# A change to a kernel

A Trainium2 kernel in Tile for eight cores. Each change is traced through the code before it is run; then its result is given, and at the end why.

## The inputs

From the reference program:

~~~python
kernel_name = 'mk_decoder_postln_d1_seqx_r8_268561'
~~~

The reference program's inputs, by name, type and shape, before any split over the cores:

~~~text
x: bfloat16 [16, 128, 256]
ctx_2048: bfloat16 [16, 128, 256]
L0_attn_Wq: bfloat16 [256, 256]
L0_attn_bq: bfloat16 [256]
L0_attn_Wk: bfloat16 [64, 256]
L0_attn_bk: bfloat16 [64]
L0_attn_Wv: bfloat16 [64, 256]
L0_attn_bv: bfloat16 [64]
L0_attn_Wo: bfloat16 [256, 256]
L0_attn_bo: bfloat16 [256]
L0_attn_q_gain: bfloat16 [16]
L0_xattn_time_decay: bfloat16 [256]
L0_xattn_time_first: bfloat16 [256]
L0_ffn_up_weight: bfloat16 [1024, 256]
L0_ffn_down_weight: bfloat16 [256, 1024]
L0_ffn_up_scale: bfloat16 [1024]
L0_ffn_down_scale: bfloat16 [256]
L0_ffn_output_scale: bfloat16 [1]
~~~

## The kernel

This version passes the check below.

~~~python
import numpy as np
import ml_dtypes
from concourse import mybir
from concourse.replica_groups import get_cc_xor_peer_info
BF = mybir.dt.bfloat16
F32 = mybir.dt.float32
ALU = mybir.AluOpType
ACTF = mybir.ActivationFunctionType
AX = mybir.AxisListType
BIG = -1.0e30
NEG = -1.0e38
BOUND_BITS = 0x41400000
def input_shard_spec():
    s = ("core_a", "core_b", "hbm")
    return {"x": (s, None, None), "ctx_2048": (s, None, None)}
def _consts():
    bf = ml_dtypes.bfloat16
    p = np.arange(128)
    inv = 1.0 / 10000.0 ** (np.arange(0, 16, 2, dtype=np.float32) / 16)
    fr = np.outer(p.astype(np.float32), inv).astype(np.float32)
    cos, sin = np.cos(fr), np.sin(fr)
    rope = np.zeros((128, 2, 20, 16), np.float32)
    rope[:, 0, :, :8] = cos[:, None]
    rope[:, 0, :, 8:] = cos[:, None]
    rope[:, 1, :, :8] = sin[:, None]
    rope[:, 1, :, 8:] = -sin[:, None]
    rope[:, :, 16:20] *= 4.0
    r = np.arange(64)
    im = np.zeros((128, 256), np.float32)
    im[:, 0:128] = np.eye(128)
    im[:, 128:192] = (p[:, None] % 64) == r[None]
    im[:, 192:256] = np.where((p[:, None] % 64) > r[None], BIG, 0.0)
    sel = np.zeros((8, 12, 128), np.float32)
    for pp in range(2):
        for gp in range(2):
            sel[pp * 4 + 2 * gp, pp * 2 + gp, 0:64] = 1.0
            sel[pp * 4 + 2 * gp + 1, pp * 2 + gp, 64:128] = 1.0
        for g in range(4):
            sel[pp * 4 + g, 4 + pp * 4 + g, :] = 1.0
    return {
        "im": im.astype(bf),
        "rope": rope.reshape(128, 640).astype(bf),
        "sel": sel.reshape(8, 1536).astype(bf),
    }
def kernel(tc, ins, outs):
    nc = tc.nc
    out = outs[0]
    cst = {k: nc.inline_tensor(v, name="c_" + k) for k, v in _consts().items()}
    V, S, G, T = nc.vector, nc.scalar, nc.gpsimd, nc.tensor
    ld, la, lg = nc.sync.dma_start, nc.scalar.dma_start, nc.gpsimd.dma_start
    inp = {k: v[:] for k, v in ins.items()}
    with tc.sbuf_pool(name="cp", bufs=1) as cp, tc.sbuf_pool(name="wk", bufs=2) as wk, \
            tc.psum_pool(name="ps", bufs=2) as ps, tc.manual_schedule():
        im = cp.tile([128, 256], BF, name="im")
        ident = im[:, 0:128]
        xt = cp.tile([128, 2, 256], BF, name="xt")
        ct = cp.tile([128, 2, 256], BF, name="ct")
        wq = cp.tile([128, 2, 256], BF, name="wq")
        wkv = cp.tile([128, 256], BF, name="wkv")
        wo = cp.tile([128, 2, 256], BF, name="wo")
        up = cp.tile([128, 8, 256], BF, name="up")
        dn = cp.tile([128, 2, 1024], BF, name="dn")
        rope = cp.tile([128, 2, 20, 16], BF, name="rope")
        sel = cp.tile([128, 12, 128], BF, name="sel")
        brow = cp.tile([128, 640], BF, name="brow")
        rows = cp.tile([4, 128], BF, name="rows")
        gain = cp.tile([128, 16], BF, name="gain")
        usb = cp.tile([128, 1024], BF, name="usb")
        dsb = cp.tile([128, 256], BF, name="dsb")
        osb = cp.tile([128, 1], BF, name="osb")
        chk = cp.tile([1, 272], BF, name="chk")
        big = cp.tile([1, 1], F32, name="big")
        tk = [cp.tile([128, 1088], BF, name=f"tk{b}") for b in range(2)]
        warm = cp.tile([128, 512], BF, name="warm")
        V.memset(warm[:], 0.0)
        V.memset(brow[:], 0.0)
        def spin(n, cols=512):
            pw = ps.tile([128, 512], F32, tag="sc", name="pw")
            for i in range(n):
                T.matmul(pw[:, 0:cols], lhsT=warm[:, 0:128], rhs=warm[:, 0:cols], start=True, stop=True)
        spin(6)
        ld(out=xt[:], in_=inp["x"].rearrange("b p d -> p b d"))
        la(out=wq[:], in_=inp["L0_attn_Wq"].rearrange("(t p) d -> p t d", p=128))
        lg(out=wkv[64:128, :], in_=inp["L0_attn_Wv"])
        ld(out=im[:], in_=cst["im"][:])
        ld(out=chk[:, 0:16], in_=inp["L0_attn_q_gain"].unsqueeze(0))
        ld(out=chk[:, 16:272], in_=inp["L0_xattn_time_first"].unsqueeze(0))
        la(out=wkv[0:64, :], in_=inp["L0_attn_Wk"])
        lg(out=brow[0:1, 256:320], in_=inp["L0_attn_bk"].unsqueeze(0))
        lg(out=brow[0:1, 320:384], in_=inp["L0_attn_bv"].unsqueeze(0))
        ld(out=brow[0:1, 0:256], in_=inp["L0_attn_bq"].unsqueeze(0))
        S.preload_act_table_set("natural_log_exp_and_others")
        ld(out=rope[:].rearrange("p a h d -> p (a h d)"), in_=cst["rope"][:])
        ld(out=gain[:], in_=inp["L0_attn_q_gain"].partition_broadcast(128))
        ld(out=wo[:], in_=inp["L0_attn_Wo"].rearrange("(t p) d -> p t d", p=128))
        ld(out=up[:], in_=inp["L0_ffn_up_weight"].rearrange("(t p) d -> p t d", p=128))
        ld(out=usb[:], in_=inp["L0_ffn_up_scale"].partition_broadcast(128))
        ld(out=dn[:], in_=inp["L0_ffn_down_weight"].rearrange("(t p) d -> p t d", p=128))
        ld(out=ct[:], in_=inp["ctx_2048"].rearrange("b p d -> p b d"))
        ld(out=dsb[:], in_=inp["L0_ffn_down_scale"].partition_broadcast(128))
        ones = cp.tile([128, 128], BF, name="ones")
        V.memset(ones[:], 1.0)
        eps = cp.tile([128, 2], F32, name="eps")
        V.memset(eps[:, 0:1], 16 * 1.1920929e-07)
        V.memset(eps[:, 1:2], 1e-5)
        nm = [cp.tile([128, 2, 128], BF, name=f"nm{b}") for b in range(2)]
        ka = [cp.tile([128, 4, 64], BF, name=f"ka{b}") for b in range(2)]
        kb = [cp.tile([128, 4, 128], BF, name=f"kb{b}") for b in range(2)]
        va = [cp.tile([128, 2, 2, 17], BF, name=f"va{b}") for b in range(2)]
        vb = [cp.tile([128, 4, 17], BF, name=f"vb{b}") for b in range(2)]
        V.memset(sel[:], 0.0)
        lg(out=sel[0:8].rearrange("p a k -> p (a k)"), in_=cst["sel"][:])
        for b in range(2):
            V.memset(nm[b][:], 0.0)
            V.memset(tk[b][:, 512:1088], 0.0)
            V.memset(kb[b][64:128, :, 0:64], 0.0)
            V.memset(va[b][:], 0.0)
            V.memset(va[b][0:64, :, 0, 16:17], 1.0)
            V.memset(va[b][64:128, :, 1, 16:17], 1.0)
            V.memset(vb[b][:, :, 16:17], 1.0)
        xT = [cp.tile([128, 2, 192], BF, name=f"xT{b}") for b in range(2)]
        wT = cp.tile([128, 2, 384], BF, name="wT")
        for b in range(2):
            pt = ps.tile([128, 2, 128], BF, tag="tp", name="pt")
            for t in range(2):
                T.transpose(pt[:, t, :], xt[:, b, t * 128:(t + 1) * 128], ident)
            V.tensor_copy(out=xT[b][:, :, 64:192], in_=pt[:])
            V.tensor_copy(out=xT[b][:, :, 0:64], in_=pt[:, :, 0:64])
        V.tensor_reduce(out=big[:], in_=chk[:], axis=AX.X, op=ALU.max, apply_absolute_value=True)
        for t in range(2):
            pt = ps.tile([128, 384], BF, tag=("sc", "st")[t], name="pt")
            for e in range(2):
                T.transpose(pt[:, e * 128:(e + 1) * 128], wq[:, e, t * 128:(t + 1) * 128], ident)
            T.transpose(pt[:, 256:384], wkv[:, t * 128:(t + 1) * 128], ident)
            S.copy(out=wT[:, t, :], in_=pt[:])
        for b in range(2):
            for c in range(2):
                V.tensor_copy(out=tk[b][:, c * 512:c * 512 + 512].rearrange("p (j x) -> p j x", x=128)[:, :, 64:128],
                              in_=im[:, 128 + c * 64:192 + c * 64].unsqueeze(1).to_broadcast([128, 4, 64]))
        for c in range(2):
            V.tensor_mul(out=rope[:, c, 0:16, :], in0=rope[:, c, 0:16, :],
                         in1=gain[:].unsqueeze(2).to_broadcast([128, 16, 16]))
        qkb = [cp.tile([128, 20, 16], BF, name=f"qkb{b}") for b in range(2)]
        pqs = []
        def project():
            pqs.clear()
            for b in range(2):
                pq = ps.tile([128, 320], F32, tag="acc", name="pq")
                T.matmul(pq[:], lhsT=xT[b][:, 0, 64:192], rhs=wT[:, 0, 0:320], start=True, stop=False)
                T.matmul(pq[:], lhsT=xT[b][:, 1, 64:192], rhs=wT[:, 1, 0:320], start=False, stop=False)
                T.matmul(pq[:], lhsT=ones[:], rhs=brow[:, 0:320], start=False, stop=True)
                pqs.append(pq)
        def project_v():
            pv = ps.tile([128, 2, 2, 64], F32, tag="st", name="pv")
            for b in range(2):
                for h, lo in enumerate((64, 0)):
                    for t in range(2):
                        T.matmul(pv[:, b, h, :], lhsT=xT[b][:, t, lo:lo + 128], rhs=wT[:, t, 320:384], start=(t == 0), stop=False)
                    T.matmul(pv[:, b, h, :], lhsT=ones[:], rhs=brow[:, 320:384], start=False, stop=True)
            pqs.append(pv)
        def head_norm(b):
            pq = pqs[b]
            sq = wk.tile([128, 320], F32, name="sq")
            ss = wk.tile([128, 20], F32, name="ss")
            rr = wk.tile([128, 20], F32, name="rr")
            t1 = wk.tile([128, 20, 16], BF, name="t1")
            t2 = wk.tile([128, 20, 16], BF, name="t2")
            (S.copy if b else V.tensor_copy)(out=qkb[b][:].rearrange("p h d -> p (h d)"), in_=pq[:])
            yield
            S.activation(out=sq[:], in_=qkb[b][:].rearrange("p h d -> p (h d)"), func=ACTF.Square)
            G.tensor_mul(out=t2[:, :, 0:8], in0=qkb[b][:, :, 8:16], in1=rope[:, 1, :, 0:8])
            G.tensor_mul(out=t2[:, :, 8:16], in0=qkb[b][:, :, 0:8], in1=rope[:, 1, :, 8:16])
            yield
            for part in range(2):
                if part == 0:
                    V.tensor_mul(out=t1[:], in0=qkb[b][:], in1=rope[:, 0])
                else:
                    V.tensor_reduce(out=ss[:], in_=sq[:].rearrange("p (h d) -> p h d", d=16), axis=AX.X, op=ALU.add)
                    S.activation(out=rr[:], in_=ss[:], func=ACTF.Ln, bias=eps[:, 0:1])
                    S.activation(out=rr[:], in_=rr[:], func=ACTF.Exp, scale=-0.5)
                yield
            V.tensor_add(out=t1[:], in0=t1[:], in1=t2[:])
            yield
            V.tensor_mul(
                out=tk[b][:, 512:1088].rearrange("p (g x) -> p g x", x=144)[:, :, 0:16],
                in0=t1[:, 16:20, :],
                in1=rr[:, 16:20].unsqueeze(2).to_broadcast([128, 4, 16]))
            yield
            V.tensor_mul(
                out=tk[b][:, 0:512].rearrange("p (j x) -> p j x", j=4)[:, :, 0:64]
                    .rearrange("p j (g d) -> p g j d", g=4),
                in0=t1[:, 0:16, :].rearrange("p (g j) d -> p g j d", g=4),
                in1=rr[:, 0:16].rearrange("p (g j) -> p g j", g=4).unsqueeze(3).to_broadcast([128, 4, 4, 16]))
            yield
        def v_copy(b):
            pv = pqs[2]
            cpy = S.copy
            cpy(out=vb[b][:, :, 0:16], in_=pv[:, b, 0].rearrange("p (g d) -> p g d", d=16))
            for i in range(2):
                cpy(out=va[b][i * 64:(i + 1) * 64, :, i, 0:16],
                    in_=pv[i * 64:(i + 1) * 64, b, 1].rearrange("p (a i d) -> p a i d", i=2, d=16)[:, :, i, :])
        qT = [cp.tile([128, 2, 4, 64], BF, name=f"qT{b}") for b in range(2)]
        def k_transpose(b):
            pk = ps.tile([128, 4, 128], BF, tag="tp", name="pk")
            for g in range(4):
                T.transpose(pk[:, g, :], tk[b][:, 512 + g * 128:640 + g * 128], ident)
            cpy = V.tensor_copy if b else S.copy
            cpy(out=ka[b][:], in_=pk[:, :, 0:64])
            cpy(out=kb[b][:, :, 64:128], in_=pk[:, :, 64:128])
            V.tensor_copy(out=kb[b][0:64, :, 0:64], in_=ka[b][0:64, :, :])
        def q_transpose(b):
            pj = ps.tile([128, 4, 128], BF, tag="tp", name="pj")
            for j in range(4):
                T.transpose(pj[:, j, :], tk[b][:, j * 128:(j + 1) * 128], ident)
            V.tensor_copy(out=qT[b][:].rearrange("p c j q -> p j c q"), in_=pj[:].rearrange("p j (c q) -> p j c q", c=2))
        def layernorm(src, dst, act):
            st = wk.tile([128, 6], F32, tag="st6", name="st")
            mv = wk.tile([128, 2], F32, tag="mv", name="mv")
            rs = wk.tile([128, 3], F32, tag="rs", name="rs")
            V.bn_stats(out=st[:], in_=src)
            V.bn_aggr(out=mv[:], in_=st[:])
            S.activation(out=rs[:, 0:1], in_=mv[:, 1:2], func=ACTF.Ln, bias=eps[:, 1:2])
            S.activation(out=rs[:, 0:1], in_=rs[:, 0:1], func=ACTF.Exp, scale=-0.5)
            yield
            if act:
                V.tensor_scalar_mul(out=rs[:, 1:2], in0=mv[:, 0:1], scalar1=-1.0)
                S.activation(out=rs[:, 2:3], in_=rs[:, 1:2], func=ACTF.Identity, scale=rs[:, 0:1])
                S.activation(out=dst, in_=src, func=ACTF.Identity, scale=rs[:, 0:1], bias=rs[:, 2:3])
            else:
                V.tensor_scalar(out=dst, in0=src, scalar1=mv[:, 0:1], scalar2=rs[:, 0:1],
                                op0=ALU.subtract, op1=ALU.mult)
        x1 = [cp.tile([128, 256], BF, name=f"x1{b}") for b in range(2)]
        woT = cp.tile([128, 2, 256], BF, name="woT")
        def attention(b):
            pa_ = ps.tile([128, 2, 4, 64], F32, tag="sc", name="pa_")
            for p in range(2):
                T.matmul(pa_[:, p], lhsT=qT[b][:, 0, 2 * p:2 * p + 2, :], rhs=ka[b][:], start=True, stop=True)
            V.tensor_reduce(out=nm[b][:, 0, 0:8].rearrange("p (a g) -> p a g", a=2), in_=pa_[:], axis=AX.X,
                            op=ALU.max, negate=True)
            yield
            pb0 = ps.tile([128, 4, 128], F32, tag="sc", name="pb0")
            T.matmul(pb0[:], lhsT=qT[b][:, 1, 0:2, :], rhs=kb[b][:], start=True, stop=True)
            V.tensor_reduce(out=nm[b][:, 1, 0:4], in_=pb0[:], axis=AX.X, op=ALU.max, negate=True)
            yield
            for part in ("sc", "st"):
                if part == "st":
                    pst = ps.tile([128, 2, 4, 64], F32, tag="st", name="pst")
                    for gp in range(2):
                        T.matmul(pst[:, gp], lhsT=ka[b][:, 2 * gp:2 * gp + 2, :], rhs=qT[b][:, 0],
                                 start=(gp == 0), stop=False)
                else:
                    pb1 = ps.tile([128, 4, 128], F32, tag="sc", name="pb1")
                    T.matmul(pb1[:], lhsT=qT[b][:, 1, 2:4, :], rhs=kb[b][:], start=True, stop=True)
                    V.tensor_reduce(out=nm[b][:, 1, 4:8], in_=pb1[:], axis=AX.X, op=ALU.max, negate=True)
                yield
            pm = ps.tile([128, 128], BF, tag="tp", name="pm")
            mt0 = wk.tile([128, 128], BF, tag="mt0", name="mt0")
            T.transpose(pm[:], nm[b][:, 0, :], ident)
            S.copy(out=mt0[:], in_=pm[:])
            psb = [ps.tile([128, 2, 4, 64], F32, tag="st", name="psb0")]
            for i in range(2):
                T.matmul(psb[0][:, i], lhsT=kb[b][:, i, :], rhs=qT[b][:, 1], start=(i == 0), stop=False)
            for gp in range(2):
                for p in range(2):
                    T.matmul(pst[:, gp, 2 * p:2 * p + 2, :], lhsT=sel[:, p * 2 + gp, :], rhs=mt0[:],
                             start=False, stop=(gp == 1 and p == 1))
            pe = wk.tile([128, 2, 4, 64], BF, tag="pea", name="pe")
            S.activation(out=pe[:], in_=pst[:], func=ACTF.Exp)
            yield
            pm = ps.tile([128, 128], BF, tag="tp", name="pm")
            mt1 = wk.tile([128, 128], BF, tag="mt1", name="mt1")
            T.transpose(pm[:], nm[b][:, 1, :], ident)
            S.copy(out=mt1[:], in_=pm[:])
            yield
            pes = []
            for gp in range(2):
                if gp:
                    psb.append(ps.tile([128, 2, 4, 64], F32, tag="st", name="psb1"))
                    for i in range(2):
                        T.matmul(psb[gp][:, i], lhsT=kb[b][:, 2 * gp + i, :], rhs=qT[b][:, 1], start=(i == 0), stop=False)
                for i in range(2):
                    for p in range(2):
                        T.matmul(psb[gp][:, i, 2 * p:2 * p + 2, :], lhsT=sel[:, 4 + p * 4 + 2 * gp + i, :], rhs=mt1[:],
                                 start=False, stop=(i == 1 and p == 1))
                pb = wk.tile([128, 2, 4, 64], BF, tag=f"peb{gp}", name="pb")
                S.activation(out=pb[:], in_=psb[gp][:], func=ACTF.Exp)
                pes.append(pb)
                yield
            yield from finish_attention(b, pe, pes)
        def finish_attention(b, pe, pes):
            po = ps.tile([128, 2, 2, 4, 17], F32, tag="acc", name="po")
            for gp in range(2):
                for p in range(2):
                    T.matmul(po[:, 0, p, 2 * gp:2 * gp + 2, :], lhsT=pe[:, gp, 2 * p:2 * p + 2, :],
                             rhs=va[b][:, gp], start=True, stop=True)
            for gp in range(2):
                for i in range(2):
                    for p in range(2):
                        T.matmul(po[:, 1, p, 2 * gp + i, :], lhsT=pes[gp][:, i, 2 * p:2 * p + 2, :],
                                 rhs=vb[b][:, 2 * gp + i, :], start=True, stop=True)
            pov = po[:].rearrange("q c p g d -> q (c p g) d")
            rec = wk.tile([128, 16], F32, name="rec")
            V.reciprocal(out=rec[:], in_=pov[:, :, 16])
            on = wk.tile([128, 2, 128], BF, name="on")
            V.tensor_mul(out=on[:].rearrange("q c (h d) -> q (c h) d", d=16), in0=pov[:, :, 0:16],
                         in1=rec[:].unsqueeze(2).to_broadcast([128, 16, 16]))
            yield
            pa = ps.tile([128, 256], F32, tag="acc", name="pa")
            T.matmul(pa[:], lhsT=ident, rhs=xt[:, b, :], start=True, stop=False)
            T.matmul(pa[:], lhsT=ones[:], rhs=brow[:, 384:640], start=False, stop=False)
            pt = ps.tile([128, 2, 128], BF, tag="tp", name="pt")
            for c in range(2):
                T.transpose(pt[:, :, c * 64:(c + 1) * 64], on[:, c, :], ident)
            oT = wk.tile([128, 2, 128], BF, name="oT")
            V.tensor_copy(out=oT[:], in_=pt[:])
            T.matmul(pa[:], lhsT=oT[:, 0, :], rhs=woT[:, 0, :], start=False, stop=False)
            T.matmul(pa[:], lhsT=oT[:, 1, :], rhs=woT[:, 1, :], start=False, stop=True)
            yield
            yield from layernorm(pa[:], x1[b][:], False)
            yield
        def bounded_attention(b):
            es = []
            for part in range(3):
                pst = ps.tile([128, 2, 4, 64], F32, tag="sc", name="pst")
                for i in range(2):
                    if part == 0:
                        T.matmul(pst[:, i], lhsT=ka[b][:, 2 * i:2 * i + 2, :], rhs=qT[b][:, 0], start=True, stop=True)
                    else:
                        T.matmul(pst[:, i], lhsT=kb[b][:, 2 * part - 2 + i, :], rhs=qT[b][:, 1], start=True, stop=True)
                pe = wk.tile([128, 2, 4, 64], BF, tag=f"fpe{part}", name="pe")
                S.activation(out=pe[:], in_=pst[:], func=ACTF.Exp)
                es.append(pe)
                yield
            yield from finish_attention(b, es[0], es[1:])
        upT = cp.tile([128, 2, 8, 128], BF, name="upT")
        dnT = cp.tile([128, 8, 256], BF, name="dnT")
        dsc = cp.tile([128, 256], BF, name="dsc")
        def prep_up():
            for t in range(2):
                for hh in range(2):
                    pt = ps.tile([128, 4, 128], BF, tag="st", name="pt")
                    for i in range(4):
                        T.transpose(pt[:, i, :], up[:, hh * 4 + i, t * 128:(t + 1) * 128], ident)
                    yield
                    sl = upT[:, t, hh * 4:hh * 4 + 4, :]
                    S.activation(out=sl, in_=pt[:], func=ACTF.Sign)
                    G.tensor_mul(out=sl, in0=sl, in1=usb[:, hh * 512:hh * 512 + 512].rearrange("p (a b) -> p a b", a=4))
                    yield
        def prep_dn():
            G.tensor_mul(out=dsc[:], in0=dsb[:], in1=osb[:].to_broadcast([128, 256]))
            for hh in range(4):
                pt = ps.tile([128, 2, 256], BF, tag="st", name="pt")
                for i in range(2):
                    for t in range(2):
                        h = hh * 2 + i
                        T.transpose(pt[:, i, t * 128:(t + 1) * 128], dn[:, t, h * 128:(h + 1) * 128], ident)
                yield
                sl = dnT[:, hh * 2:hh * 2 + 2, :]
                S.activation(out=sl, in_=pt[:], func=ACTF.Sign)
                G.tensor_mul(out=sl, in0=sl, in1=dsc[:].unsqueeze(1).to_broadcast([128, 2, 256]))
                yield
        ctT = [cp.tile([128, 2, 128], BF, name=f"ctT{b}") for b in range(2)]
        cols = cp.tile([128, 4], F32, name="cols")
        edec = cp.tile([128, 2], F32, name="edec")
        ccp = cp.tile([128, 2], F32, name="ccp")
        ccn = cp.tile([128, 2], F32, name="ccn")
        wneg = cp.tile([128, 2, 128], F32, name="wneg")
        G.memset(wneg[:], 0.0)
        wdec = cp.tile([128, 2, 130], F32, name="wdec")
        unr = cp.tile([128, 2], F32, name="unr")
        fdec = cp.tile([128, 2], F32, name="fdec")
        G.memset(wdec[:], 0.0)
        def prep_ct():
            for b in range(2):
                pt = ps.tile([128, 2, 128], BF, tag="tp", name="pt")
                for t in range(2):
                    T.transpose(pt[:, t, :], ct[:, b, t * 128:(t + 1) * 128], ident)
                V.tensor_copy(out=ctT[b][:], in_=pt[:])
        def clear():
            G.memset(every[1][:, 1:, :], 0.0)
        def prep_decay():
            pt = ps.tile([128, 4], BF, tag="tp", name="pt")
            T.transpose(pt[:], rows[:], ident[0:4, 0:4])
            S.copy(out=cols[:], in_=pt[:])
            S.activation(out=edec[:], in_=cols[:, 0:2], func=ACTF.Exp)
            G.tensor_sub(out=ccp[:], in0=edec[:], in1=cols[:, 2:4])
            G.tensor_sub(out=ccn[:], in0=cols[:, 2:4], in1=edec[:])
            for t in range(2):
                G.tensor_scalar(out=wneg[:, t, :], in0=wneg[:, t, :], scalar1=edec[:, t:t + 1], scalar2=-1.0,
                                op0=ALU.add, op1=ALU.mult)
                G.memset(wneg[:, t, 127:128], NEG)
        def bounded_decay():
            pt = ps.tile([128, 4], BF, tag="tp", name="pt")
            T.transpose(pt[:], rows[:], ident[0:4, 0:4])
            S.activation(out=edec[:], in_=pt[:, 0:2], func=ACTF.Exp)
            S.mul(out=unr[:], in_=pt[:, 2:4], mul=-1.0)
            S.activation(out=fdec[:], in_=edec[:], func=ACTF.Exp, scale=-1.0)
            for t in range(2):
                G.tensor_scalar_add(out=wdec[:, t, 1:129], in0=wdec[:, t, 1:129], scalar1=fdec[:, t:t + 1])
        wop = cp.tile([128, 2, 2, 128], BF, name="wop")
        def permute_wo():
            for e in range(2):
                for a in range(2):
                    G.tensor_copy(out=wop[:, e, :, a * 64:a * 64 + 64].rearrange("p x (g d) -> p x g d", g=4),
                                  in_=wo[:, e, :].rearrange("p (g a x d) -> p a x g d", g=4, a=2, x=2)[:, a])
        def prep_wo():
            for jj in range(2):
                pt = ps.tile([128, 256], BF, tag="st", name="pt")
                for e in range(2):
                    T.transpose(pt[:, e * 128:(e + 1) * 128], wop[:, e, jj, :], ident)
                V.tensor_copy(out=woT[:, jj, :], in_=pt[:])
        x2 = [cp.tile([128, 256], BF, name=f"x2{b}") for b in range(2)]
        z = [cp.tile([128, 257], F32, name=f"z{b}") for b in range(2)]
        ab = [cp.tile([128, 2, 258], BF, name=f"ab{b}") for b in range(2)]
        for b in range(2):
            G.memset(z[b][:, 0:1], NEG)
            G.memset(ab[b][:, :, 0:2], 0.0)
        def wkv_layer(b):
            vT = ctT[b][:].rearrange("p t s -> p (t s)")
            pt = ps.tile([128, 256], BF, tag="tp", name="pt")
            for t in range(2):
                T.transpose(pt[:, t * 128:(t + 1) * 128], x1[b][:, t * 128:(t + 1) * 128], ident)
            V.tensor_tensor_scan(out=z[b][:, 1:257], data0=pt[:], data1=wneg[:].rearrange("p t s -> p (t s)"),
                                 initial=NEG, op0=ALU.max, op1=ALU.add)
            d1 = wk.tile([128, 256], F32, name="d1")
            V.tensor_sub(out=d1[:], in0=z[b][:, 0:256], in1=pt[:])
            yield
            m1 = wk.tile([128, 2, 256], F32, name="m1")
            m2 = wk.tile([128, 2, 256], F32, name="m2")
            V.tensor_scalar_min(out=m1[:, 0, :], in0=d1[:], scalar1=0.0)
            V.tensor_scalar(out=m1[:, 1, :], in0=d1[:], scalar1=0.0, scalar2=-1.0, op0=ALU.max, op1=ALU.mult)
            ex = wk.tile([128, 2, 256], BF, name="ex")
            ey = wk.tile([128, 2, 256], BF, name="ey")
            for t in range(2):
                sl = slice(t * 128, (t + 1) * 128)
                S.activation(out=m2[:, 0, sl], in_=d1[:, sl], func=ACTF.Relu, bias=ccn[:, t:t + 1], scale=-1.0)
            S.activation(out=ex[:], in_=m1[:], func=ACTF.Exp)
            yield
            for t in range(2):
                sl = slice(t * 128, (t + 1) * 128)
                S.activation(out=m2[:, 1, sl], in_=d1[:, sl], func=ACTF.Relu, bias=ccp[:, t:t + 1])
            S.activation(out=ey[:], in_=m2[:], func=ACTF.Exp, scale=-1.0)
            ev = wk.tile([128, 256], BF, name="ev")
            ew = wk.tile([128, 256], BF, name="ew")
            V.tensor_tensor_scan(out=ab[b][:, 0, 2:258], data0=ex[:, 0, :], data1=ex[:, 1, :], initial=0.0,
                                 op0=ALU.mult, op1=ALU.add)
            V.tensor_mul(out=ev[:], in0=ex[:, 1, :], in1=vT)
            V.tensor_tensor_scan(out=ab[b][:, 1, 2:258], data0=ex[:, 0, :], data1=ev[:], initial=0.0,
                                 op0=ALU.mult, op1=ALU.add)
            G.tensor_mul(out=ew[:], in0=ey[:, 1, :], in1=vT)
            yield
            nd = wk.tile([128, 2, 256], BF, name="nd")
            rc = wk.tile([128, 256], F32, name="rc")
            rb = wk.tile([128, 256], BF, name="rb")
            V.tensor_mul(out=nd[:, 0, :], in0=ab[b][:, 0, 1:257], in1=ey[:, 0, :])
            V.tensor_add(out=nd[:, 0, :], in0=nd[:, 0, :], in1=ey[:, 1, :])
            S.activation(out=rc[:], in_=nd[:, 0, :], func=ACTF.Ln)
            S.activation(out=rb[:], in_=rc[:], func=ACTF.Exp, scale=-1.0)
            V.tensor_mul(out=nd[:, 1, :], in0=ab[b][:, 1, 1:257], in1=ey[:, 0, :])
            V.tensor_add(out=nd[:, 1, :], in0=nd[:, 1, :], in1=ew[:])
            pa = ps.tile([128, 256], F32, tag="acc", name="pa")
            T.matmul(pa[:], lhsT=ident, rhs=x1[b][:], start=True, stop=False)
            yield
            y = wk.tile([128, 256], BF, name="y")
            V.tensor_mul(out=y[:], in0=nd[:, 1, :], in1=rb[:])
            for t in range(2):
                T.matmul(pa[:, t * 128:(t + 1) * 128], lhsT=y[:, t * 128:(t + 1) * 128], rhs=ident,
                         start=False, stop=(t == 1))
            yield
            yield from layernorm(pa[:], x2[b][:], False)
            yield
        exq = [cp.tile([128, 2, 130], BF, name=f"exq{b}") for b in range(2)]
        evq = [cp.tile([128, 2, 130], BF, name=f"evq{b}") for b in range(2)]
        st2 = [cp.tile([128, 2, 2, 130], BF, name=f"st2{b}") for b in range(2)]
        for b in range(2):
            G.memset(exq[b][:], 0.0)
            G.memset(evq[b][:], 0.0)
        def bounded_wkv(b):
            pt = ps.tile([128, 2, 128], BF, tag="tp", name="pt")
            for t in range(2):
                T.transpose(pt[:, t, :], x1[b][:, t * 128:(t + 1) * 128], ident)
            ek = wk.tile([128, 2, 128], BF, tag="ek", name="ek")
            ev = wk.tile([128, 2, 128], BF, tag="evf", name="ev")
            for t in range(2):
                S.activation(out=exq[b][:, t, 1:129], in_=pt[:, t, :], func=ACTF.Exp, bias=unr[:, t:t + 1])
            S.activation(out=ek[:], in_=pt[:], func=ACTF.Exp)
            yield
            flat = wdec[:].rearrange("p t s -> p (t s)")
            V.tensor_mul(out=evq[b][:, :, 1:129], in0=exq[b][:, :, 1:129], in1=ctT[b][:])
            V.tensor_tensor_scan(out=st2[b][:, 0].rearrange("p t s -> p (t s)"), data0=flat,
                                 data1=exq[b][:].rearrange("p t s -> p (t s)"), initial=0.0, op0=ALU.mult, op1=ALU.add)
            V.tensor_mul(out=ev[:], in0=ek[:], in1=ctT[b][:])
            yield
            den = wk.tile([128, 2, 128], BF, tag="den", name="den")
            num = wk.tile([128, 2, 128], BF, tag="num", name="num")
            rc = wk.tile([128, 2, 128], F32, tag="frc", name="rc")
            rb = wk.tile([128, 2, 128], BF, tag="frb", name="rb")
            V.tensor_add(out=den[:], in0=st2[b][:, 0, :, 0:128], in1=ek[:])
            S.activation(out=rc[:], in_=den[:], func=ACTF.Ln)
            S.activation(out=rb[:], in_=rc[:], func=ACTF.Exp, scale=-1.0)
            V.tensor_tensor_scan(out=st2[b][:, 1].rearrange("p t s -> p (t s)"), data0=flat,
                                 data1=evq[b][:].rearrange("p t s -> p (t s)"), initial=0.0, op0=ALU.mult, op1=ALU.add)
            V.tensor_add(out=num[:], in0=st2[b][:, 1, :, 0:128], in1=ev[:])
            pa = ps.tile([128, 256], F32, tag="acc", name="pa")
            T.matmul(pa[:], lhsT=ident, rhs=x1[b][:], start=True, stop=False)
            yield
            y = wk.tile([128, 2, 128], BF, tag="fy", name="y")
            V.tensor_mul(out=y[:], in0=num[:], in1=rb[:])
            for t in range(2):
                T.matmul(pa[:, t * 128:(t + 1) * 128], lhsT=y[:, t, :], rhs=ident, start=False, stop=(t == 1))
            yield
            yield from layernorm(pa[:], x2[b][:], False)
            yield
        lg(out=brow[0:1, 384:640], in_=inp["L0_attn_bo"].unsqueeze(0))
        lg(out=rows[0:2, :], in_=inp["L0_xattn_time_decay"].rearrange("(a p) -> a p", p=128))
        lg(out=rows[2:4, :], in_=inp["L0_xattn_time_first"].rearrange("(a p) -> a p", p=128))
        lg(out=osb[:], in_=inp["L0_ffn_output_scale"].partition_broadcast(128))
        mine = [cp.tile([128, 256], BF, name=f"mine{b}") for b in range(2)]
        every = [cp.tile([128, 8, 256], BF, name=f"every{b}") for b in range(2)]
        def ffn_layer(b):
            pt = ps.tile([128, 2, 128], BF, tag="tp", name="pt")
            for t in range(2):
                T.transpose(pt[:, t, :], x2[b][:, t * 128:(t + 1) * 128], ident)
            xT2 = wk.tile([128, 2, 128], BF, name="xT2")
            V.tensor_copy(out=xT2[:], in_=pt[:])
            pa = ps.tile([128, 256], F32, tag="acc", name="pa")
            T.matmul(pa[:], lhsT=ident, rhs=x2[b][:], start=True, stop=False)
            yield
            hd = wk.tile([128, 8, 128], BF, name="hd")
            phs = []
            for hh in range(2):
                ph = ps.tile([128, 4, 128], F32, tag=("sc", "st")[hh], name="ph")
                for i in range(4):
                    h = hh * 4 + i
                    T.matmul(ph[:, i, :], lhsT=upT[:, 0, h, :], rhs=xT2[:, 0, :], start=True, stop=False)
                    T.matmul(ph[:, i, :], lhsT=upT[:, 1, h, :], rhs=xT2[:, 1, :], start=False, stop=True)
                phs.append(ph)
            S.activation(out=hd[:, 0:4, :], in_=phs[0][:], func=ACTF.Relu)
            yield
            V.tensor_scalar_max(out=hd[:, 4:8, :], in0=phs[1][:], scalar1=0.0)
            yield
            for h in range(8):
                T.matmul(pa[:], lhsT=hd[:, h, :], rhs=dnT[:, h, :], start=False, stop=(h == 7))
            yield
            yield from layernorm(pa[:], mine[b][:], False)
            yield
        def emit(order, attn, wkv_, decay):
            gens = {"pu": prep_up(), "pd": prep_dn()}
            for b in range(2):
                gens.update({f"hn{b}": head_norm(b), f"a{b}": attn(b), f"w{b}": wkv_(b), f"f{b}": ffn_layer(b)})
            project()
            once = {"v0": lambda: v_copy(0), "v1": lambda: v_copy(1), "k0": lambda: k_transpose(0),
                    "k1": lambda: k_transpose(1), "q0": lambda: q_transpose(0), "q1": lambda: q_transpose(1),
                    "wo": prep_wo, "wp": permute_wo, "dc": decay, "ct": prep_ct, "me": clear,
                    "pv": project_v}
            for name in order.split():
                if name[:2] in ("pu", "pd") and len(name) == 2:
                    next(gens[name], None)
                    next(gens[name], None)
                elif name in ("Pu", "Pd"):
                    next(gens[name.lower()], None)
                elif name[0] == "s":
                    spin(int(name[1:]))
                elif name in once:
                    once.pop(name)()
                else:
                    next(gens[name], None)
            assert not once and all(next(g, 0) == 0 for g in gens.values())
        flag = nc.values_load(big[:].bitcast(mybir.dt.int32), min_val=0, max_val=0x7fffffff)
        with tc.If(flag < BOUND_BITS, preferred_fallthrough_block=True) as cmp:
            emit("""
                hn0 hn1 hn0 hn1 pv hn0 hn1 v0 hn0 v1 hn0 hn1 wp Pu hn0 hn0 hn1 k0 q0 s1 hn1 hn1 Pu a0 a0 k1 q1 a0 wo ct a1 a0 a1 a1 dc
                a0 pu a1 a0 pu a0 w0 pu a1 w0 a1 w0 a1 pd w1 w0 pd w1 w0 pd w1 w0 pd w1 f0 w1 me
                f0 w1 f0 f1 f0 f1 f0 f1 f0 f1 f1 f1
            """, bounded_attention, bounded_wkv, bounded_decay)
        with cmp.Else():
            emit("""
                pv wp hn0 hn0 hn0 wo hn1 hn0 pu pu hn1 hn0 hn0 hn1 hn0 hn1 k0 q0 pu pu hn1 hn1 v0 v1 me hn1 a0 a0 k1 a0 q1 a0 a0
                a1 dc a0 a0 a0 a1 a1 ct a0 a1 a1 a0 a1 a1 a0 a1 a0 a1 w0 a1 w0 a1 w0 pd pd a1
                w0 w1 pd w0 w1 w0 w1 pd w0 f0 w1 f0 w1 f0 w1 f0 w1 f1 f0 f1 f0 f1 f1 f1 f1
            """, attention, wkv_layer, prep_decay)
        with tc.collective(replica_groups=[list(range(8))], shared_outs=[every[0][:], every[1][:]], sems=2) as cc_:
            inc = cc_.remote_dma_broadcast_einops(every[0][:], mine[0][:], remote_sem=cc_.sems[0],
                                                  repeat="R p f -> S p R f")
            cc_.wait_inc(cc_.sems[0], inc, acquire=[every[0][:]])
            for arm in tc.SwitchCoreId([mybir.EngineType.Pool], n=128):
                rank = arm.logical % 8
                base = arm.logical - rank
                if rank:
                    to = get_cc_xor_peer_info(arm.logical, rank, node_id_4=arm.node_id_4)
                    cc_.remote_dma(every[1][:, rank, :], mine[1][:], remote_sem=cc_.sems[1], pid=to.peer_pid,
                                   routing_id=to.peer_routing_id, dma_engine_mask=to.peer_dma_mask)
                else:
                    total = sum(bin(get_cc_xor_peer_info(base + r, r, node_id_4=arm.node_id_4).peer_dma_mask).count("1")
                                for r in range(1, 8))
                    cc_.wait_inc(cc_.sems[1], total, acquire=[every[1][:, 1:, :]])
        view = out[:].rearrange("(r b) p d -> b p r d", b=2)
        for h in range(2):
            (nc.sync, nc.scalar)[h].dma_start(out=view[0, :, 4 * h:4 * h + 4, :], in_=every[0][:, 4 * h:4 * h + 4, :])
        nc.sync.dma_start(out=view[1, :, 0, :], in_=mine[1][:])
        nc.sync.dma_start(out=view[1, :, 1:5, :], in_=every[1][:, 1:5, :])
        nc.scalar.dma_start(out=view[1, :, 5:8, :], in_=every[1][:, 5:8, :])
~~~

## The check

Each version is built for the chip and then run in the instruction-level simulator with its race detector on. The run must end, and the outputs must be finite and agree with the reference within bounds. A version can fail by a data race, a semaphore race, a deadlock, NaN or inf, wrong values, a read of memory that it has not written, or a refusal by the build. The simulator fills memory that was never written with NaN and refuses most reads of bytes that still belong to an earlier tile. Tile gives a tile its slot at its first write; tiles of one tag take their slots in the order in which the code first writes them, while other ready work may be reordered; a deadlock over slots is found when the kernel is built.

## Change 1, to the kernel above

~~~diff
--- before.py
+++ after.py
@@ -298,6 +298,10 @@
                     for p in range(2):
                         T.matmul(po[:, 1, p, 2 * gp + i, :], lhsT=pes[gp][:, i, 2 * p:2 * p + 2, :],
                                  rhs=vb[b][:, 2 * gp + i, :], start=True, stop=True)
+            pa = ps.tile([128, 256], F32, tag="acc", name="pa")
+            T.matmul(pa[:], lhsT=ident, rhs=xt[:, b, :], start=True, stop=False)
+            T.matmul(pa[:], lhsT=ones[:], rhs=brow[:, 384:640], start=False, stop=False)
+            yield
             pov = po[:].rearrange("q c p g d -> q (c p g) d")
             rec = wk.tile([128, 16], F32, name="rec")
             V.reciprocal(out=rec[:], in_=pov[:, :, 16])
@@ -305,14 +309,12 @@
             V.tensor_mul(out=on[:].rearrange("q c (h d) -> q (c h) d", d=16), in0=pov[:, :, 0:16],
                          in1=rec[:].unsqueeze(2).to_broadcast([128, 16, 16]))
             yield
-            pa = ps.tile([128, 256], F32, tag="acc", name="pa")
-            T.matmul(pa[:], lhsT=ident, rhs=xt[:, b, :], start=True, stop=False)
-            T.matmul(pa[:], lhsT=ones[:], rhs=brow[:, 384:640], start=False, stop=False)
             pt = ps.tile([128, 2, 128], BF, tag="tp", name="pt")
             for c in range(2):
                 T.transpose(pt[:, :, c * 64:(c + 1) * 64], on[:, c, :], ident)
             oT = wk.tile([128, 2, 128], BF, name="oT")
             V.tensor_copy(out=oT[:], in_=pt[:])
+            yield
             T.matmul(pa[:], lhsT=oT[:, 0, :], rhs=woT[:, 0, :], start=False, stop=False)
             T.matmul(pa[:], lhsT=oT[:, 1, :], rhs=woT[:, 1, :], start=False, stop=True)
             yield
@@ -484,12 +486,15 @@
             for t in range(2):
                 S.activation(out=exq[b][:, t, 1:129], in_=pt[:, t, :], func=ACTF.Exp, bias=unr[:, t:t + 1])
             S.activation(out=ek[:], in_=pt[:], func=ACTF.Exp)
+            pa = ps.tile([128, 256], F32, tag="acc", name="pa")
+            T.matmul(pa[:], lhsT=ident, rhs=x1[b][:], start=True, stop=False)
+            G.tensor_mul(out=ev[:], in0=ek[:], in1=ctT[b][:])
             yield
             flat = wdec[:].rearrange("p t s -> p (t s)")
-            V.tensor_mul(out=evq[b][:, :, 1:129], in0=exq[b][:, :, 1:129], in1=ctT[b][:])
             V.tensor_tensor_scan(out=st2[b][:, 0].rearrange("p t s -> p (t s)"), data0=flat,
                                  data1=exq[b][:].rearrange("p t s -> p (t s)"), initial=0.0, op0=ALU.mult, op1=ALU.add)
-            V.tensor_mul(out=ev[:], in0=ek[:], in1=ctT[b][:])
+            yield
+            V.tensor_mul(out=evq[b][:, :, 1:129], in0=exq[b][:, :, 1:129], in1=ctT[b][:])
             yield
             den = wk.tile([128, 2, 128], BF, tag="den", name="den")
             num = wk.tile([128, 2, 128], BF, tag="num", name="num")
@@ -498,11 +503,10 @@
             V.tensor_add(out=den[:], in0=st2[b][:, 0, :, 0:128], in1=ek[:])
             S.activation(out=rc[:], in_=den[:], func=ACTF.Ln)
             S.activation(out=rb[:], in_=rc[:], func=ACTF.Exp, scale=-1.0)
+            yield
             V.tensor_tensor_scan(out=st2[b][:, 1].rearrange("p t s -> p (t s)"), data0=flat,
                                  data1=evq[b][:].rearrange("p t s -> p (t s)"), initial=0.0, op0=ALU.mult, op1=ALU.add)
             V.tensor_add(out=num[:], in0=st2[b][:, 1, :, 0:128], in1=ev[:])
-            pa = ps.tile([128, 256], F32, tag="acc", name="pa")
-            T.matmul(pa[:], lhsT=ident, rhs=x1[b][:], start=True, stop=False)
             yield
             y = wk.tile([128, 2, 128], BF, tag="fy", name="y")
             V.tensor_mul(out=y[:], in0=num[:], in1=rb[:])
@@ -569,14 +573,14 @@
         flag = nc.values_load(big[:].bitcast(mybir.dt.int32), min_val=0, max_val=0x7fffffff)
         with tc.If(flag < BOUND_BITS, preferred_fallthrough_block=True) as cmp:
             emit("""
-                hn0 hn1 hn0 hn1 pv hn0 hn1 v0 hn0 v1 hn0 hn1 wp Pu hn0 hn0 hn1 k0 q0 s1 hn1 hn1 Pu a0 a0 k1 q1 a0 wo ct a1 a0 a1 a1 dc
-                a0 pu a1 a0 pu a0 w0 pu a1 w0 a1 w0 a1 pd w1 w0 pd w1 w0 pd w1 w0 pd w1 f0 w1 me
-                f0 w1 f0 f1 f0 f1 f0 f1 f0 f1 f1 f1
+                hn0 hn1 hn0 hn1 pv hn0 hn1 v0 hn0 v1 hn0 hn1 wp Pu hn0 hn0 hn1 k0 q0 s1 hn1 hn1 Pu a0 a0 k1 q1 a0 wo ct a1 a0 a0 a1 a1 dc
+                a0 a1 a0 pu a0 a1 a1 pu a0 a1 w0 pu a1 w0 w0 a1 w0 pd w0 w1 w0 w1 w1 pd w0 w1 w1 pd w0 w1 f0 w1 pd f0 w1 me
+                f0 f1 f0 f1 f0 f1 f0 f1 f1 f1
             """, bounded_attention, bounded_wkv, bounded_decay)
         with cmp.Else():
             emit("""
                 pv wp hn0 hn0 hn0 wo hn1 hn0 pu pu hn1 hn0 hn0 hn1 hn0 hn1 k0 q0 pu pu hn1 hn1 v0 v1 me hn1 a0 a0 k1 a0 q1 a0 a0
-                a1 dc a0 a0 a0 a1 a1 ct a0 a1 a1 a0 a1 a1 a0 a1 a0 a1 w0 a1 w0 a1 w0 pd pd a1
+                a1 dc a0 a0 a0 a1 a1 ct a0 a0 a0 a1 a1 a0 a1 a1 a0 a1 a0 a1 a1 a1 w0 a1 w0 a1 w0 pd pd a1
                 w0 w1 pd w0 w1 w0 w1 pd w0 f0 w1 f0 w1 f0 w1 f0 w1 f1 f0 f1 f0 f1 f1 f1 f1
             """, attention, wkv_layer, prep_decay)
         with tc.collective(replica_groups=[list(range(8))], shared_outs=[every[0][:], every[1][:]], sems=2) as cc_:
~~~

### Trace

1. The hunks in order.
   - `finish_attention`: `pa` (PSUM, tag "acc") and its first two matmuls move up beside `po`, also tag "acc", with a new yield after them.
   - Same function: a new yield stands after the `oT` copy, before the two `woT` matmuls.
   - `bounded_wkv` first part: `pa` (tag "acc") and its identity matmul move to the first stage. `ev` is now made by GpSimd from `ek` and `ctT[b]`.
   - `bounded_wkv` middle: the `evq` product moves after the first scan, behind a yield.
   - `bounded_wkv` later: a yield stands between the `rb` work and the second scan, and the old `pa` lines go.
   - Both order strings change.

2. New operands. `G.tensor_mul(out=ev[:], in0=ek[:], in1=ctT[b][:])` has three SBUF tiles of [128, 2, 128] bf16, so the rule that GpSimd cannot touch PSUM is not met. `ev` is allocated above it, `ek` is written by the `Exp` above it, and `ctT` is written at `ct`, before any `w0`. Tile supplies the ScalarE to GpSimd wait and the GpSimd to VectorE wait for `num`. Legal.

3. Is `evq` still complete before its scan? Its product is stage 3 and the second scan is stage 5. It reads columns 1:129 of `exq`, written in stage 1, and the pad columns were zeroed by `G.memset`. The first scan reads `exq`, not `evq`. Closed by that order.

4. Are the generators exhausted, as the closing assert demands? `bounded_attention` now yields 3 times, then after `pa` (4), `on` (5), `oT` (6), the `woT` matmuls (7), inside layernorm (8), and at the end (9). The string holds nine `a0` and nine `a1`. `bounded_wkv` yields 8 times and the string holds eight `w0` and eight `w1`. Each `f` has 6. `pd` occurs 4 times with two nexts each, against 8 yields. `Pu Pu pu pu pu` gives 8. In Else, `attention` yields 8 + 6 = 14. The string has 5 + 9 `a0` and 14 `a1`. The assert holds.

5. Data order in the bounded string. `x1[0]` is written at a0(9), before w0(1). `x1[1]` is written at a1(9), before w1(1). `x2[0]` is written at w0(8), before f0(1), and `x2[1]` at w1(8), before f1(1). The fourth `pd` comes before f0(2), while `dnT` is first read at f0(4). `woT` comes from `wo`, before a0(7). Values keep their sources.

6. Slots of tag "acc". The pool is `ps` with `bufs=2`, so two tiles can be live. `pq` of b = 0 and 1 are released after the first `hn0` and `hn1` copies, and both slots are free before attention ends.

7. First trips: a0(1), a0(2), a0(3), a1(1) use tag "sc" only. a0(4) writes `po0` into slot A and `pa0` into slot B. a0(5) reads `po0` for `rec` and `on`, so slot A is releasable. a1(2), a1(3) use "sc". a0(6) transposes `on` and copies `oT`. `pa0` still holds slot B, with its last matmuls not yet issued.

8. Middle trip: the string reads `dc a0 a1 a0 pu a0 a1 a1`, that is a0(6), a1(4), a0(7), `pu`, a0(8), a1(5), a1(6). a1(4) first writes `po1`, which takes slot A. It then runs `T.matmul(pa[:], lhsT=ident, rhs=xt[:, b, :], start=True, stop=False)` for `pa1`. Is there a slot? Slot A holds `po1`, read only in a1(5). Slot B holds `pa0`, whose `woT` matmuls are in a0(7) and whose last reader is the layernorm write in a0(9). Three tiles are wanted for two slots.

9. Could the wait be met by another engine? The release of `pa0` needs `T.matmul(pa[:], lhsT=oT[:, 0, :], rhs=woT[:, 0, :], ...)` of a0(7), a TensorE instruction written after the blocked `pa1` matmul. The release of `po1` comes through VectorE in a1(5). But `rec` and `on` of a1(5) need only `po1`, whose matmuls precede the blocked one. VectorE's written order puts a0(8)'s `bn_stats` on `pa0` ahead of a1(5), and that waits for a0(7) on TensorE. In the written order both exits lead back behind the blocked matmul.

10. Would reordering break the cycle? If TensorE's a0(7) matmuls were taken ahead of `pa1`, the cycle would vanish. The body stands under `tc.manual_schedule()`, with hand-placed stages, which indicates that the written order is kept. What that context does is not in the printed lines. The Trainium skill's TensorE page says that MATMULs start and complete in program order and only LDWEIGHTS is pulled ahead, so the chip does not undo a fixed order.

11. Comparison with the old string: there `pa0` was allocated in a0(5) and finished in that same stage, and a1(5) came after a0(7), the old last stage. Never more than two "acc" tiles were needed at once.

12. Other "acc" places. w0(1) follows a0(9), with `pa1` and the new `pa` as the two tiles. w1(1) follows a1(9). f0(1) follows w0(8), and f1(1) follows w1(8). In Else, a1(9) comes just after a0(14), and w0(4) just after a1(14), so `pa0` is gone both times. All fit. The `tp` tile of stage 6 is copied out in its own stage.

13. Weighing: data flow, operands and stage counts hold. The one fault is a1(4) between a0(6) and a0(7), where the third "acc" tile waits on TensorE work written behind it. In written order it is certain, on every run, and would be found as a slot deadlock when the kernel is built. Doubt remains only over whether the scheduler may take a0(7) first. The forecast is a deadlock.

Verdict before the run: it deadlocks (chance of passing: 20 in 100).

### Result

The version deadlocked.

~~~text
concourse.bass_interp.DeadlockException: Deadlock detected!
Tile pa_472 (needed by I-473, InstMatmult from kernel.py::302) is waiting for a slot of tag 'acc' of pool 'ps' (bufs=2); all of that tag's slots are held by pa_430, po_459.
If the tiles on a line above must be live at the same time, raise bufs= for their tag or give some of them another tag.
Core 0, ins I-474, InstMatmult from kernel.py::303 deadlocked waiting for instruction I-473, InstMatmult from kernel.py::302 to start in instruction I-474
Core 0, ins I-475, InstMatmult from kernel.py::318 deadlocked waiting for instruction I-474, InstMatmult from kernel.py::303 to start in instruction I-475
Core 0, ins I-476, InstMatmult from kernel.py::319 deadlocked waiting for instruction I-475, InstMatmult from kernel.py::318 to start in instruction I-476
Core 0, ins I-478, InstMatmult from kernel.py::345 deadlocked waiting for instruction I-476, InstMatmult from kernel.py::319 to start in instruction I-478
Core 0, ins I-479, InstMatmult from kernel.py::345 deadlocked waiting for instruction I-478, InstMatmult from kernel.py::345 to start in instruction I-479
Core 0, ins I-480, InstMatmult from kernel.py::345 deadlocked waiting for instruction I-479, InstMatmult from kernel.py::345 to start in instruction I-480
Core 0, ins I-481, InstMatmult from kernel.py::345 deadlocked waiting for instruction I-480, InstMatmult from kernels/tile_own_3
~~~

## Trying a fix

Step 8 found it: pa_472, wanted by the identity matmul at line 302, is pa1 of a1(4). The holders are po_459 (po1) and pa_430 (pa0). I-475 and I-476, lines 318 and 319, are the woT matmuls of a0(7), queued behind I-473. The message is cut afterwards.

~~~diff
--- before.py
+++ after.py
@@ -575,5 +575,5 @@
             emit("""
                 hn0 hn1 hn0 hn1 pv hn0 hn1 v0 hn0 v1 hn0 hn1 wp Pu hn0 hn0 hn1 k0 q0 s1 hn1 hn1 Pu a0 a0 k1 q1 a0 wo ct a1 a0 a0 a1 a1 dc
-                a0 a1 a0 pu a0 a1 a1 pu a0 a1 w0 pu a1 w0 w0 a1 w0 pd w0 w1 w0 w1 w1 pd w0 w1 w1 pd w0 w1 f0 w1 pd f0 w1 me
+                a0 a0 pu a0 pu a0 a1 a1 a1 a1 w0 pu a1 w0 w0 a1 w0 pd w0 w1 w0 w1 w1 pd w0 w1 w1 pd w0 w1 f0 w1 pd f0 w1 me
                 f0 f1 f0 f1 f0 f1 f0 f1 f1 f1
             """, bounded_attention, bounded_wkv, bounded_decay)
~~~

a1(4) now follows a0(9), so pa0 is gone when po1 and pa1 take the two acc slots. a1(5) reads po1 out before w0(1) needs a slot. Later acc tiles never exceed two, and Else already orders a1(9) after a0(14). Stage counts stay nine, eight and six. The st, sc and tp tiles fit. The remaining risk is a value or race fault in the changed wkv stages that the deadlock hid. Chance of passing: 92 in 100.

The patched version passed the check.

The run confirms that the reordered string cures the slot cycle for the check, and that no second fault in the changed `bounded_wkv` stages stops it there; the patched version was not run on a chip. It keeps `pa` beside `po` and gives up interleaving a1(4) to a1(6) with a0(7) to a0(9). Else needs no mending, since a1(9) already follows a0(14). No hunk was tested alone.

## Why change 1 failed

The rule comes from the message and the code: the tiles of a tag that are live together must fit its slots, and where one more is wanted, some slot must be freed by instructions that do not wait behind the one that wants it, in its own queue or through another engine's. Under `tc.manual_schedule()` the written TensorE order was kept.

Before the change, a(4) allocated only `po`, and `pa` came in a(5), after `po` had been read. The old string put a1(5) after a0(7), then the last stage.

On a chip. The build stops while the instructions are being ordered, so no program exists and nothing reaches a chip.

The trace in hindsight. The forecast was right. Step 8 decided it, and step 9 followed both exits back to the blocked matmul.

One step is loose. Step 11 says the old `pa0` was "finished in that same stage". Only its matmuls ended in a0(5), while the layernorm kept the tile live through a0(7). Its conclusion still holds, since the old a1(5) came after a0(7).

Step 10 rested on unprinted behaviour of `tc.manual_schedule()`. The result settles that doubt for this kernel: the scheduler did not take a0(7) first. The patched version leaves the stages as changed and moves a1(4) behind a0(9), and it passed, so the order string alone was enough to mend it.

To carry over. When an accumulator's allocation moves to an earlier stage of interleaved generators under a manual schedule, walk the order string and count the tag's live tiles at each allocation. Where one more is wanted, check that some slot is freed by instructions that are not held behind the waiting one, in its own queue or through another engine's; being written later on another engine is not by itself a fault.
